# A change to a kernel

A Trainium2 kernel in raw Bass. Each change is traced through the code before it is run; then its result is given, and at the end why.

## The inputs

From the reference program:

~~~python
kernel_name = 'mk_conv_attn_hybrid_d2_conv_nchw256_r4_ddac19'
~~~

The reference program's inputs, by name, type and shape:

~~~text
x: float32 [4, 64, 56, 56]
L0_conv_w1c: float32 [32, 64]
L0_conv_b1c: float32 [32]
L0_conv_w2c: float32 [32, 64]
L0_conv_b2c: float32 [32]
L0_conv_w3c: float32 [64, 64]
L0_conv_b3c: float32 [64]
L0_conv_bn1_g: float32 [32]
L0_conv_bn1_b: float32 [32]
L0_conv_bn1_m: float32 [32]
L0_conv_bn1_v: float32 [32]
L0_conv_cw1: float32 [32, 32]
L0_conv_bn2_g: float32 [32]
L0_conv_bn2_b: float32 [32]
L0_conv_bn2_m: float32 [32]
L0_conv_bn2_v: float32 [32]
L0_conv_cw2: float32 [8, 32]
L0_conv_cw2_b: float32 [8]
L1_attn_att_w: float32 [192]
L1_attn_z_w: float32 [64, 128]
L1_attn_z_b: float32 [64]
L1_attn_r_w: float32 [64, 128]
L1_attn_r_b: float32 [64]
L1_attn_f_w: float32 [64, 128]
L1_attn_f_b: float32 [64]
L1_ffn_Wg: float32 [64, 8]
L1_ffn_bg: float32 [8]
L1_ffn_W1: float32 [8, 64, 256]
L1_ffn_b1: float32 [8, 256]
L1_ffn_W2: float32 [8, 256, 64]
L1_ffn_b2: float32 [8, 64]
~~~

## The kernel

This version passes the check below. Parts that the changes do not touch are left out, as marked.

~~~python
from contextlib import ExitStack
import numpy as np
import concourse.bass as bass
from concourse import mybir
F32 = mybir.dt.float32
F16 = mybir.dt.float16
ALU = mybir.AluOpType
ACT = mybir.ActivationFunctionType
AX = mybir.AxisListType
B, C, H, W = 4, 64, 56, 56
PIX = H * W
PAIRS = B // 2
K, PAD = 7, 3
HP, WP = H + 2 * PAD, W + 2 * PAD
CR = 32
NH, SP = 8, 8
NQ = 4
ROWS = 8
CH = ROWS * W
NCH = H // ROWS
STEPS = 2 * K
# ... lines 22 to 25 left out
BANK = 512
EPS = 1e-5
def taps(j):
    return j // 2, NQ * (j % 2), NQ if j % 2 == 0 else K - NQ
# ... lines 30 to 35 left out
CONV_COLS, CONV_N = columns([
    ("w1", PAIRS * 128), ("w2", PAIRS * 128), ("w3", 2 * PAIRS * 128), ("cw1", 128), ("cw2", 32),
    ("pair_mean", 128), ("tap_in", 32), ("rot1", 128), ("rot2", 128), ("tap_sum_all", 128),
# ... lines 39 to 42 left out
def conv_prepare(nc, x, consts, tok_c, cst, tok, x1, x2p, x3st, x3_dram, x3_sent):
    with ExitStack() as ctx:
        def sb(name, shape, dt=F32):
            return ctx.enter_context(nc.sbuf_tensor(name, shape, dt))
        def sem(name):
            return ctx.enter_context(nc.semaphore(name))
# ... lines 49 to 57 left out
        half = sb("cp_half", [128, 2])
# ... lines 59 to 80 left out
        def mat(name, i=0, n=128):
            a = CONV_COLS[name][0] + i * n
            return cst[:, a:a + n]
        with nc.Block() as block:
# ... lines 85 to 98 left out
            def _(pool):
                pool.wait_ge(var_ready, 1)
                pool.tensor_tensor(bnv[:, :], bnv[:, :], half[:, :], ALU.pow).then_inc(rstd_ready, 1)
                pool.wait_ge(var_ready, 2)
                pool.tensor_tensor(rstd[:, :], var[:, :], half[:, :], ALU.pow).then_inc(rstd_ready, 1)
            @block.vector
            def _(v):
# ... lines 106 to 111 left out
                v.tensor_copy(half[:, 0:1], vec("mhalf"))
                v.tensor_copy(half[:, 1:2], vec("mhalf"))
# ... lines 114 to 116 left out
                link(v.tensor_tensor(tmp[:, 0:1], vec("g1"), bnv[:, 0:1], ALU.mult))
                link(v.tensor_tensor(tmp[:, 1:2], vec("g2"), bnv[:, 1:2], ALU.mult))
                link(v.tensor_tensor(tmp[:, 2:3], vec("b1"), vec("m1"), ALU.subtract))
                link(v.scalar_tensor_tensor(out=tmp[:, 2:3], in0=tmp[:, 2:3], scalar=tmp[:, 0:1],
                                            in1=vec("t1"), op0=ALU.mult, op1=ALU.add))
                link(v.tensor_tensor(tmp[:, 3:4], vec("b2"), tmp[:, 0:1], ALU.mult))
                link(v.tensor_tensor(vec("m2"), vec("m2"), tmp[:, 1:2], ALU.mult))
                link(v.tensor_tensor(vec("t2"), vec("t2"), vec("m2"), ALU.subtract))
                v.tensor_scalar(cwt[:, :], mat("cw1"), tmp[:, 1:2], None, ALU.mult).then_inc(bn_ready, 1)
                v.wait_ge(cw_turned, 1)
                v.tensor_copy(mat("cw1"), psx[:, 1, 0, 0:128]).then_inc(cw_copied, 1)
# ... lines 128 to 134 left out
                link(v.tensor_tensor(mom[:, :, 0], mv[:, :, 0], mv[:, :, 0], ALU.mult))
# ... lines 136 to 139 left out
                link(v.tensor_tensor(var[:, :], gm[:, :, 0], gm[:, :, 0], ALU.mult))
# ... lines 141 to 143 left out
                for t in range(PAIRS):
                    v.tensor_scalar(xn[:, t, :], xin[:, t, :], gm[:, t, 0:1], rstd[:, t:t + 1],
                                    ALU.subtract, ALU.mult).then_inc(xn_ready, 1)
# ... lines 147 to 161 left out
            def _(act):
# ... lines 163 to 165 left out
                for k in range(NCH):
# ... lines 167 to 171 left out
                    act.activation(x2v[:, rows, PAD:PAD + W], ps[:, 1, :].rearrange("p (r c) -> p r c", c=W),
                                   ACT.Identity, bias=tmp[:, 3:4], scale=tmp[:, 0:1]).then_inc(evac_done, 1)
                    for s in range(2):
                        x3v = x3st[:, s, 0:PADDED].rearrange("p (r c) -> p r c", c=WP)
                        act.activation(x3v[:, rows, PAD:PAD + W],
                                       ps[:, 2 + s, :].rearrange("p (r c) -> p r c", c=W), ACT.Identity,
                                       bias=vec("b3b" if s else "b3a")).then_inc(evac_done, 1)
            @block.tensor
            def _(pe):
                pe.wait_ge(c_in, 16)
                pe.wait_ge(bn_ready, 1)
                pe.transpose(psx[:, 1, 0, 0:128], cwt[:, :], mat("ident")).then_inc(cw_turned, 1)
                pe.wait_ge(moments, 1)
                pe.matmul(psx[:, 0, 0, 0:4], mat("pair_mean"), mom[:, :, :].rearrange("p t m -> p (t m)"),
                          start=True, stop=True).then_inc(grouped, 1)
                for k in range(NCH):
# ... lines 188 to 191 left out
                    for o, name, i in ((0, "w1", 0), (1, "w2", 0), (2, "w3", 0), (3, "w3", PAIRS)):
                        for t in range(PAIRS):
# ... lines 194 to 196 left out
                            ins = pe.matmul(psx[part, k % 2, o, 0:CH], mat(name, i + t)[:, part],
                                            xn[:, t, k * CH:(k + 1) * CH], start=True, stop=True,
                                            tile_position=(0, 64 * t))
                    ins.then_inc(conv_done, 1)
def conv_main(nc, x, cst, front, win, x3_dram, x3_sent, conv_out, tres_in, last_in, early_added):
    with ExitStack() as ctx:
# ... lines 203 to 206 left out
        def sem(name):
            return ctx.enter_context(nc.semaphore(name))
        QCH = CH // NQ
        EXT = QCH // 2
        ND, RING = 3, 18
        diff = sb("cm_diff", [128, ND, NQ, CH])
        hid = sb("cm_hid", [128, 2, B, CH])
        lg = sb("cm_lg", [128, RING, CH])
        prod = sb("cm_prod", [128, 2, NQ, CH + EXT])
        top = sb("cm_top", [128, 2, CH])
        topb = sb("cm_topb", [128, CH])
        rden_q = sb("cm_rden_q", [128, 2, EXT])
        rden_d = sb("cm_rden_d", [128, NQ, QCH])
        rden = sb("cm_rden", [128, CH])
        cout = sb("cm_cout", [128, 2, CH])
        ps_hid = psum("cm_ps_hid", [128, B, BANK])
        ps_lg = psum("cm_ps_lg", [128, BANK])
        ps_acc = psum("cm_ps_acc", [128, 2, BANK])
        ps_ev = psum("cm_ps_ev", [128, BANK])
        sub_done = sem("cm_sub_done")
        relu_done = sem("cm_relu_done")
        hid_done = sem("cm_hid_done")
# ... lines 229 to 235 left out
        ev_done = sem("cm_ev_done")
        ext_done = sem("cm_ext_done")
        win_in = [sem(f"cm_win_in{a}") for a in range(2)]
        prod_done = sem("cm_prod_done")
        acc_done = sem("cm_acc_done")
        acc_out = sem("cm_acc_out")
        rden_done = sem("cm_rden_done")
        rden_placed = sem("cm_rden_placed")
        wide_done = sem("cm_wide_done")
        wide_out = sem("cm_wide_out")
# ... lines 246 to 259 stand in the diff
        def vec(name):
            a = CONV_COLS["vec"][0] + VEC[name]
            return cst[:, a:a + 1]
        def step_at(T, d):
# ... lines 264 to 291 stand in the diff
            return win[:, c % 2, 4 * hs:4 * hs + 4, dy * WP:(dy + ROWS) * WP] \
                .rearrange("p s (r c) -> p s r c", c=WP)[:, :, :, x0:x0 + W]
        def lane_bias(s):
            return vec("cw2b" if taps(s % STEPS)[2] == NQ else "cw2b3")
        tres, xa = tokens_of_front(front), second_window(win)
        with nc.Block() as block:
            @block.sync
            def _(sp):
# ... lines 300 to 303 left out
                for i in range(NCH + 2):
                    if i < NCH:
                        if i >= 2:
                            sp.wait_ge(prod_done, (i - 1) * 2 * STEPS)
                        for b in range(B):
                            src = bass.AP(tensor=x3_dram.tensor, offset=b * NH * SP * STAGE + i * (ROWS * WP),
                                          ap=[[1, NQ], [SP * STAGE, NH], [STAGE, SP], [1, WIN]])
                            sp.dma_start(win[32 * b:32 * b + 32, i % 2, :, :], src).then_inc(win_in[i % 2], 16)
                    if i >= 2:
                        c = i - 2
                        sp.wait_ge(out_done, c + 1)
                        for r in range(4):
                            dst = bass.AP(tensor=conv_out.tensor, offset=r * PIX + c * CH,
                                          ap=[[C * PIX, B], [SP * PIX, NH], [4 * PIX, 2], [1, CH]])
                            sp.dma_start(dst, cout[32 * r:32 * r + 32, :, :]).then_inc(out_sent, 16)
                        sp.wait_ge(out_sent, (c + 1) * 64)
                    if i == NCH:
                        sp.wait_ge(sub_done, N)
                        sp.wait_ge(hid_done, N)
                        sp.wait_ge(prod_done, (NCH - 1) * 2 * STEPS)
# ... lines 324 to 330 left out
            def _(pool):
                def sub(s):
                    c, k = divmod(s, STEPS)
                    dy, x0, n = taps(k)
                    if s >= ND:
                        pool.wait_ge(hid_done, s - ND + 1)
                    a = bass.AP(tensor=front, offset=c * CH, ap=[[PIX + PADDED, 128], [0, n], [1, CH]])
                    b = bass.AP(tensor=front, offset=c * (ROWS * WP) + PIX + dy * WP + x0,
                                ap=[[PIX + PADDED, 128], [1, n], [WP, ROWS], [1, W]])
                    pool.tensor_tensor(diff[:, s % ND, 0:n, :].rearrange("p n (r c) -> p n r c", c=W),
                                       a.rearrange("p n (r c) -> p n r c", c=W), b, ALU.subtract).then_inc(sub_done, 1)
                def shift(s):
                    c, k = divmod(s, STEPS)
                    if k == 0:
                        pool.wait_ge(top_done, 2 * c + 2)
# ... lines 346 to 367 stand in the diff
                    pool.tensor_tensor(tres[:, t, early], tres[:, t, early], xa[:, t, early],
                                       ALU.add).then_inc(early_added, 1)
            @block.vector
            def _(v):
                def running(s):
                    c, k = divmod(s, STEPS)
                    v.wait_ge(logit_out, s + 1)
# ... lines 375 to 383 left out
                def across(c, turn):
                    v.wait_ge(rot_done, 2 * c + turn + 1)
                    if turn == 1 and c >= 1:
                        v.wait_ge(shift_done, c * STEPS)
                    v.tensor_tensor(topb[:, :] if turn else top[:, c % 2, :], ps_lg[:, 0:CH], top[:, c % 2, :],
                                    ALU.max).then_inc(top_done, 1)
                def product(s, hs):
                    c, k = divmod(s, STEPS)
                    if by_pool(s, hs):
# ... lines 393 to 402 stand in the diff
                v.memset(rden_d[:, :, :], 0.0).then_inc(lanes_done, 1)
                for T in TURNS:
                    c = chunk_at(T, MUL_D)
                    if c is not None:
                        v.wait_ge(wide_out, c + 1)
                        v.tensor_tensor(cout[:, :, :], cout[:, :, :],
                                        rden[:, :].unsqueeze(1).broadcast_to([128, 2, CH]),
                                        ALU.mult).then_inc(out_done, 1)
                    c = chunk_at(T, WIDE_D)
                    if c is not None:
                        v.wait_ge(acc_out, c + 1)
                        v.reciprocal(rden_q[:, :, :], rden_q[:, :, :]).then_inc(rden_done, 1)
                    if step_at(T, 2) is not None:
                        running(T - 2)
                    if step_at(T, SUM_D) is not None:
                        product(T - SUM_D, 0)
                    for turn, d in ((1, SECOND_TURN), (0, FIRST_TURN)):
# ... lines 420 to 427 stand in the diff
                    n = taps(s % STEPS)[2]
                    act.wait_ge(sub_done, s + 1)
                    act.activation(diff[:, s % ND, 0:n, :], diff[:, s % ND, 0:n, :], ACT.Relu).then_inc(relu_done, 1)
                def hidden(s):
                    n = 32 * taps(s % STEPS)[2]
                    act.wait_ge(hid_done, s + 1)
                    if s >= 2:
                        act.wait_ge(logit_done, s - 1)
                    act.activation(hid[0:n, s % 2, :, :], ps_hid[0:n, :, 0:CH], ACT.Relu,
                                   bias=vec("t2")[0:n]).then_inc(hrelu_done, 1)
                def logits(s):
                    act.wait_ge(logit_done, s + 1)
                    act.activation(lg[:, s % RING, :], ps_lg[:, 0:CH], ACT.Identity,
                                   bias=lane_bias(s)).then_inc(logit_out, 1)
# ... lines 442 to 459 stand in the diff
                        act.wait_ge(out_sent, c * 64)
                    act.copy(rden_q[:, :, :], ps_acc[:, :, CH:CH + EXT])
                    act.copy(cout[:, :, :], ps_acc[:, :, 0:CH]).then_inc(acc_out, 1)
                def place(c):
                    act.wait_ge(rden_done, c + 1)
                    if c == 0:
                        act.wait_ge(lanes_done, 2)
                    else:
                        act.wait_ge(wide_done, c)
                    for q in range(NQ):
                        part = slice(32 * q, 32 * q + 32)
                        ins = act.copy(rden_d[part, q, :], rden_q[part, :, :].rearrange("p h n -> p (h n)"))
                    ins.then_inc(rden_placed, 1)
                def widened(c):
                    act.wait_ge(wide_done, c + 1)
                    if c >= 1:
# ... lines 476 to 489 stand in the diff
                    if c is not None:
                        widened(c)
                    c = chunk_at(T, OUT_D)
                    if c is not None:
# ... lines 494 to 499 stand in the diff
                    n = taps(s % STEPS)[2]
                    if s >= 1:
                        pe.wait_ge(hrelu_done, s)
                    pe.wait_ge(relu_done, s + 1)
                    for q in range(n):
                        for b in range(B):
                            rows = slice(32 * b, 32 * b + 32)
                            ins = pe.matmul(ps_hid[32 * q:32 * q + 32, b, 0:CH], mat("cw1")[rows, 32 * b:32 * b + 32],
                                            diff[rows, s % ND, q, :], start=True, stop=True,
                                            tile_position=(32 * b, 32 * q))
                    ins.then_inc(hid_done, 1)
                def logits(s):
                    c, k = divmod(s, STEPS)
# ... lines 513 to 519 left out
                    for b in range(B):
                        ins = pe.matmul(ps_lg[32 * b:32 * b + 32, 0:CH], mat("cw2", 32), hid[:, s % 2, b, :],
                                        start=True, stop=True, tile_position=(0, 32 * b))
                    ins.then_inc(logit_done, 1)
                def rotate(c, turn):
                    pe.wait_ge(run_done, min(N, (c + 1) * STEPS + turn))
                    if turn == 1:
                        pe.wait_ge(top_done, 2 * c + 1)
                    pe.matmul(ps_lg[:, 0:CH], mat("rot1" if turn else "rot2"), top[:, c % 2, :], start=True,
                              stop=True).then_inc(rot_done, 1)
                def widen(c, T):
                    pe.wait_ge(run_done, min(N, T - 1))
                    pe.wait_ge(rden_placed, c + 1)
                    pe.matmul(ps_lg[:, 0:CH], mat("tap_sum_all"), rden_d[:, :, :].rearrange("p q n -> p (q n)"),
                              start=True, stop=True).then_inc(wide_done, 1)
# ... lines 535 to 557 stand in the diff
                        if c is not None:
                            rotate(c, turn)
                    c = chunk_at(T, WIDE_D)
                    if c is not None:
# ... lines 562 to 569 stand in the diff
GROUP = 4
NG = -(-NT // GROUP)
E, HID = 8, 256
HT = E * HID // 128
EP = E // 2
BACK = 13
TOK_COLS, TOK_N = columns([
# ... lines 577 to 591 left out
def attention(nc, tok, tres, xa, xhat, xT, xs, vh, vl, wa, attn, early_added, last_in, t1_dram, in_t, rden_dram):
    with ExitStack() as ctx:
# ... lines 594 to 597 left out
        def sem(name):
            return ctx.enter_context(nc.semaphore(name))
        QT = 4
        HALF_KEYS = (NT - 1) // 2 * TT
        KEYS = HALF_KEYS // 4
        PARTS = 8
# ... lines 604 to 619 left out
        rden = sb("at_rden", [128, CH])
# ... lines 621 to 677 left out
        def mat(name, i=0, n=128):
            a = TOK_COLS[name][0] + i * n
            return tok[:, a:a + n]
# ... lines 681 to 685 left out
        def prob_of(s):
            return prob_last[:, :].unsqueeze(1) if s == SL - 1 else prob[:, s % NP, :, :]
        def steps(eng, body):
            assert NCH % 2 == 1
            for b in range(B):
                body(b, 0, b * NCH, b % 2)
                body(b, 1, b * NCH + 1, (b + 1) % 2)
                with eng.Fori(0, (NCH - 3) // 2) as pair:
# ... lines 694 to 704 left out
        def rough_range(b, q):
            if b == B:
                return range(0)
            first = QT * PARTS
            per = (MAXIMA - first) // (NCH - 1)
            return range(first + per * (q - 1) if q else 0, first + per * q)
        def top_tiles(q):
            first = -(-q * CH // TT)
            return range(first, min(NT, -(-(q + 1) * CH // TT)))
# ... lines 714 to 735 left out
        def group_columns(g):
            tiles = group_tiles(g)
            return slice(tiles[0] * TT, tiles[0] * TT + sum(tile_tokens(n) for n in tiles))
        def first_bank(k):
            return ps_s[:, k % 4 // 2, k % 2, 0:CH]
        with nc.Block() as block:
            @block.sync
            def _(sp):
# ... lines 744 to 747 left out
                def stack(t):
# ... lines 749 to 759 left out
                    for i in range(2):
                        b = 2 * t + i
                        for half in range(2):
                            keys = slice(half * HALF_KEYS, (half + 1) * HALF_KEYS)
                            sp.dma_start(xs[64 * half:64 * half + C - 1, b, 0:HALF_KEYS],
                                         hi[t][64 * i:64 * i + C - 1, keys]).then_inc(spread[b], 16)
                            sp.dma_start(xs[64 * half:64 * half + 64, b, HALF_KEYS:2 * HALF_KEYS],
# ... lines 767 to 778 left out
                def denominators(m, k, n):
                    sp.wait_ge(sums_out, n + 1)
                    for a in range(2):
                        sp.dma_start(halves[:, a, :],
                                     stage[64 * a + C - 1:64 * a + C, n % 2, :]
                                     .rearrange("p (a n) -> p a n", n=DN)).then_inc(gathered, 16)
                    sp.dma_start(moved_half[sum_rows(m), n % 2, :],
                                 stage[sum_rows(m + 1), n % 2, :]).then_inc(half_in, 16)
                    sp.wait_ge(inverted, n + 1)
                    sp.dma_start(rden_dram.rearrange("o (a n) -> (o a) n", n=DN), den[:, :]).then_inc(rden_sent, 16)
                    sp.wait_ge(rden_sent, (n + 1) * 16)
                    if n > 0:
                        sp.wait_ge(divided, n + 2)
                    sp.dma_start(rden[:, :], rden_dram.broadcast_to([128, CH])).then_inc(rden_in, 16)
                stack(0)
                for i in range(B * NCH):
                    if i >= 2:
                        denominators(*divmod(i - 2, NCH), i - 2)
# ... lines 797 to 802 left out
                for i in range(B * NCH - 2, B * NCH):
                    denominators(*divmod(i, NCH), i)
# ... lines 805 to 807 left out
            def _(pool):
# ... lines 809 to 818 left out
                def finish(m, k, n, par):
# ... lines 820 to 826 left out
                    pool.tensor_tensor(at, at, rden[sum_rows(m), :], ALU.mult).then_inc(divided, 1)
# ... lines 828 to 832 left out
            def _(pe):
                def turn(t, g):
# ... lines 835 to 840 left out
                    for n in group_tiles(g):
                        w = tile_tokens(n)
                        ins = pe.matmul(turn_bank(t, g)[0:w, (n % GROUP) * 128:(n % GROUP) * 128 + 128],
                                        tres[:, t, n * TT:n * TT + w], mat("centre"), start=True, stop=True)
                    ins.then_inc(turned, 1)
                def turn_back(t, g):
# ... lines 847 to 849 left out
                    elif g >= 2:
                        pe.wait_ge(back_out, t * NG + g - 1)
                    for n in group_tiles(g):
                        w = tile_tokens(n)
                        ins = pe.transpose(back_bank(t, g)[:, (n % GROUP) * TT:(n % GROUP) * TT + w],
                                           xT[0:w, t, n, :], mat("ident")[0:w, 0:w])
                    ins.then_inc(back, 1)
                def project(b, k, bank):
                    image = slice(64 * (b % 2), 64 * (b % 2) + 64)
                    for copy in range(2):
                        ins = pe.matmul(bank[64 * copy:64 * copy + 64, :], proj[image, :], xhat[image, b // 2, columns_of(k)],
                                        start=True, stop=True, tile_position=(64 * (b % 2), 64 * copy))
                    ins.then_inc(v_done, 1)
                def rough_scores(b, q, i, j):
                    e = rough_range(b, q)[j]
                    a, part = divmod(e, PARTS)
                    kb, half = divmod(part, 2)
                    if j >= RB:
                        pe.wait_ge(rough_max, b * MAXIMA + e - RB + 1)
                    elif j == TURN_BANK and i > 0:
                        pe.wait_ge(top_half, i)
                    elif j == PROJECT_BANK and i > 0 and before(b, q, 1)[0] < B - 1:
                        pe.wait_ge(vl_done, i + NCH)
                    w = query_rows(a)
                    rows = slice(64 * half, 64 * half + 64)
                    queries = vh[rows, b, a * TT:a * TT + w]
                    ins = pe.matmul(ps_m[0:w, j % RB, 0:KEYS], queries, xs[rows, b, kb * KEYS:(kb + 1) * KEYS],
                                    start=True, stop=True, tile_position=(64 * half, 0))
                    if part == PARTS - 2:
                        ins = pe.matmul(ps_m[0:w, j % RB, KEYS:KEYS + LAST], queries, xs[rows, b, 2 * HALF_KEYS:PIX],
                                        start=True, stop=True, tile_position=(64 * half, 0))
                    ins.then_inc(rough_done, 1)
                def scores(m, k, n, par, s, part):
# ... lines 883 to 885 left out
                    if s == SL - 1:
                        half = vl if part else vh
                        ins = pe.matmul(bank[0:LAST, 0, :], xs[:, m, 2 * HALF_KEYS:PIX], half[:, m, columns_of(k)],
                                        start=(part == 0), stop=(part == 1))
                    else:
                        for h, half in enumerate((vh, vl)):
                            for a in range(2):
                                rows = slice(64 * a, 64 * a + 64)
                                at = part * HALF_KEYS + s * TT
                                ins = pe.matmul(bank[:, a, :], xs[rows, m, at:at + TT], half[rows, m, columns_of(k)],
                                                start=(part + h == 0), stop=(part + h == 2), tile_position=(64 * a, 0))
                    if part == 1:
                        ins.then_inc(score_done, 1)
                def sums(m, n, s, a):
                    if a == 0:
                        if s == 0 and isinstance(n, int) and n == 0:
                            pe.wait_ge(prob_zero, 1)
                        elif s == 0:
                            pe.wait_ge(sums_out, n)
                        pe.wait_ge(exp_done, n * SL + s + 1)
                    t = tiles(s)[a]
                    i = m % 2
                    ins = pe.matmul(ps_a[64 * a:64 * a + 64, 0:CH], xT[:, m // 2, t, 64 * i:64 * i + 64],
                                    prob_of(s)[:, a, :], start=(s == 0), stop=(s + a == SL - 1), tile_position=(0, 64 * a))
                    if a == len(tiles(s)) - 1:
                        ins.then_inc(sum_done, 1)
                pe.matmul(ps_s[:, 0, 0, 0:3 * C], mat("drop"), mat("wa", 0, 3 * C), start=True, stop=True)
                pe.matmul(ps_s[:, 0, 1, 0:1], mat("drop"), vec("wb"), start=True, stop=True).then_inc(folded, 1)
# ... lines 914 to 926 left out
                def body(b, q, i, par):
# ... lines 928 to 938 left out
                    for s in range(SL):
                        if attend and s >= LAG + 1 and (s % 2 == 1 or s == SL - 1):
                            for back in range(s - LAG - s % 2, s - LAG + 1):
                                for a in range(len(tiles(back))):
                                    sums(m, i - 1, back, a)
# ... lines 944 to 961 left out
                        if b < B and s == turn_at(q):
                            count = len(top_tiles(q))
                            pe.wait_ge(top_done, i + 1)
                            pe.transpose(ps_m[0:count, TURN_BANK, 0:TT], mtop[:, 0:count],
                                         mat("ident")).then_inc(top_turned, 1)
# ... lines 967 to 974 left out
            def _(act):
# ... lines 976 to 979 left out
                def body(b, q, i, par):
# ... lines 981 to 983 left out
                    for s in range(SL):
                        if step != (0, 0):
# ... lines 986 to 995 left out
                            act.activation(prob_of(s)[0:w, 0:a, :], ps_s[0:w, (s + 1 - par) % 2, 0:a, 0:CH],
                                           ACT.Exp).then_inc(exp_done, 1)
# ... lines 998 to 1037 left out
            def _(v):
# ... lines 1039 to 1063 left out
                def normalize(t, g):
                    at = by_row(xT[:, t, :, :], g)
                    v.wait_ge(rstd_done, t * NG + g + 1)
                    v.tensor_tensor(at, at, rstd[0:group_rows(g), t, rows(g)].unsqueeze(2).broadcast_to(list(at.shape)),
                                    ALU.mult).then_inc(normed, 1)
# ... lines 1069 to 1074 left out
                def second_half(t):
                    v.wait_ge(hi_done, NG + t)
                    v.scalar_tensor_tensor(out=lo[t], in0=xhat[:, t, :], scalar=vec("keep"), in1=hi[t],
                                           op0=ALU.mult, op1=ALU.subtract).then_inc(split, 1)
# ... lines 1079 to 1109 left out
                def invert(n):
# ... lines 1111 to 1113 left out
                    v.reciprocal(den[:, :], den[:, :]).then_inc(inverted, 1)
                def body(b, q, i, par):
# ... lines 1116 to 1137 left out
                    if b < B:
# ... lines 1139 to 1145 left out
                        v.tensor_scalar(mrow[0:count, :], ps_m[0:count, TURN_BANK, 0:TT], -1.0, None,
                                        ALU.mult).then_inc(top_half, 1)
# ... lines 1148 to 1150 left out
                last = B * NCH - 1
                block_out(last, last % 2)
                invert(last)
def gates_and_experts(nc, tok, ffn_c, wa, xhat, xT, attn, tres, in_t, t1_dram, out):
    with ExitStack() as ctx:
        def sb(name, shape, dt=F32):
            return ctx.enter_context(nc.sbuf_tensor(name, shape, dt))
        def sem(name):
            return ctx.enter_context(nc.semaphore(name))
        R = NT * 2
# ... lines 1161 to 1177 left out
        lg = sb("ge_lg", [128, R, E])
# ... lines 1179 to 1256 left out
        def mat(name, i=0, n=128):
            cols, tile = (FFN_COLS, ffn) if name in FFN_COLS else (TOK_COLS, tok)
            a = cols[name][0] + i * n
            return tile[:, a:a + n]
# ... lines 1261 to 1284 left out
        with nc.Block() as block:
# ... lines 1286 to 1309 left out
            def _(pe):
                def gate_input(n):
# ... lines 1312 to 1318 left out
                    for i in range(2):
                        part = slice(64 * i, 64 * i + 64)
                        ins = pe.matmul(gate_bank(n)[part, 0:CH], mat("wx", 2 * j + i, C)[part, :],
                                        xhat[part, t, columns_of(k)], start=True, stop=False,
                                        tile_position=(64 * i, 64 * i))
                    ins.then_inc(input_done, 1)
                def gate_sums(n):
                    (t, k), j = divmod(n // 3, NCH), n % 3
                    pe.wait_ge(input_done, n + 1)
                    for i in range(2):
                        part = slice(64 * i, 64 * i + 64)
                        other = slice(64 - 64 * i, 128 - 64 * i)
                        ins = pe.matmul(gate_bank(n)[part, 0:CH], wa[other, j * C:(j + 1) * C],
                                        attn[other, 2 * t + 1, columns_of(k)], start=False, stop=True,
                                        tile_position=(64 - 64 * i, 64 * i))
# ... lines 1334 to 1468 left out
                def fold(b, u):
                    i = b % 2
                    pe.wait_ge(sum_done, u * 3 + 3)
                    pe.matmul(ps_t[64 * i:64 * i + 64, 0:CH], mat("fold", 0, C), total[:, 1, :], start=True,
                              stop=True, tile_position=(0, 64 * i)).then_inc(total_done, 1)
# ... lines 1474 to 1482 left out
            def _(act):
# ... lines 1484 to 1519 left out
                for i in range(FRONT):
# ... lines 1521 to 1527 left out
                    if i == 4:
                        act.wait_ge(ffn_in, 16)
                        act.copy(w1h[:, :], mat("w1", 0, E * HID)).then_inc(cast, 1)
                    if i == 5:
                        act.copy(spread16[:, :], mat("spread", 0, 2 * EP * 128)).then_inc(cast, 1)
# ... lines 1533 to 1551 left out
                def body(b, k, u, before):
                    for j in range(HT):
# ... lines 1554 to 1557 left out
                        act.activation(hid[:, j % NHB, :], hidden_bank(j)[:, 0:CH], ACT.Gelu,
                                       bias=mat("b1", n, 1)).then_inc(gelu_done, 1)
# ... lines 1560 to 1564 left out
            def _(v):
# ... lines 1566 to 1570 left out
                def residual_of_gates(t, k):
# ... lines 1572 to 1579 left out
                    v.scalar_tensor_tensor(out=tres[:, t, at], in0=r, scalar=0.5, in1=tres[:, t, at],
                                           op0=ALU.mult, op1=ALU.add).then_inc(used, 1)
# ... lines 1582 to 1591 left out
                def normalize(t, g):
                    at = by_row(xT[:, t, :, :], g)
                    v.wait_ge(rstd_done, t * NG + g + 1)
                    v.tensor_tensor(at, at, rstd[0:group_rows(g), rows_of(g)].unsqueeze(2).broadcast_to(list(at.shape)),
                                    ALU.mult).then_inc(normed, 1)
# ... lines 1597 to 1626 left out
                def weights(t):
# ... lines 1628 to 1632 left out
                    v.tensor_tensor(lg[:, :, :], one1[:, :, :], eq[:, :, :], ALU.add).then_inc(w_done, 1)
# ... lines 1634 to 1641 left out
                for i in range(FRONT):
# ... lines 1643 to 1650 left out
                    if i == BACK_D + 1:
                        v.wait_ge(cast, 1)
                        v.tensor_tensor(w1l[:, :], mat("w1", 0, E * HID), w1h[:, :], ALU.subtract).then_inc(w1l_done, 1)
# ... lines 1654 to 1698 left out
                def body(b, k, u, before):
                    for ep in range(EP):
# ... lines 1701 to 1710 left out
                        v.scalar_tensor_tensor(out=part[:, ep, :], in0=out_bank(b, k, ep)[:, 0:CH], scalar=mat("b2", ep, 1),
                                               in1=wide[:, :], op0=ALU.add,
                                               op1=ALU.mult).then_inc(part_done, 1)
# ... lines 1714 to 1816 left out
def build(nc, x, conv_c, tok_c, ffn_c, out):
# ... lines 1818 to 1821 left out
    with ExitStack() as whole:
# ... lines 1823 to 1844 left out
        with nc.sbuf_tensor("attn", [128, B, PIX], F32) as attn:
            with nc.sbuf_tensor("vh", [128, B, PIX], F16) as vh, nc.sbuf_tensor("vl", [128, B, PIX], F16) as vl:
# ... lines 1847 to 1911 left out
~~~

## The check

Each version is built for the chip and then run in the instruction-level simulator with its race detector on. The run must end, and the outputs must be finite and agree with the reference within bounds. A version can fail by a data race, a semaphore race, a deadlock, NaN or inf, wrong values, a read of memory that it has not written, or a refusal by the build. The simulator fills memory that was never written with NaN and refuses most reads of bytes that still belong to an earlier tile. The race detector takes semaphore waits and drains, with what follows from them, as order. Queue order serves between TensorE's matmuls and transposes, except in the row-tile case below; on another engine it does not order a compute instruction's write after an earlier compute instruction's read, whatever the distance. It also counts as data races, when nothing orders them, two engines on one PSUM bank and 32-partition quadrant, reads included; two matmuls from different row tiles of one tiling mode into one bank and quadrant; and two Pool instructions in which different Q7 cores both read or both write the same 16 partitions, the cores being counted from each operand's start partition. A wait on an engine's compute instruction covers its earlier compute instructions. Most reads of SBUF or PSUM bytes last written under another tensor's name are refused, padding included.

## Change 1, to the kernel above

~~~diff
--- before.py
+++ after.py
@@ -246,14 +246,18 @@
         out_done = sem("cm_out_done")
         out_sent = sem("cm_out_sent")
         lanes_done = sem("cm_lanes_done")
+        last_ev_done = sem("cm_last_ev_done")
         flat_ev_done = sem("cm_flat_ev_done")
         pool_prod_done = sem("cm_pool_prod_done")
+        den_done = sem("cm_den_done")
+        last_rden_done = sem("cm_last_rden_done")
         N = NCH * STEPS
         SHIFT_D, SUM_D = 17, 18
         LAST = STEPS - 1
         FIRST_TURN, SECOND_TURN = LAST + 2, LAST + 3
         OUT_D, WIDE_D, MUL_D = LAST + SUM_D + 1, LAST + SUM_D + 2, LAST + SUM_D + 3
-        TURNS = range(-1, N - STEPS + MUL_D + 1)
+        POOL_LATE, AHEAD = 2, 2
+        TURNS = range(-1, N + SUM_D + POOL_LATE + 1)
         def mat(name, n=128):
             a = CONV_COLS[name][0]
             return cst[:, a:a + n]
@@ -264,28 +268,30 @@
             return T - d if 0 <= T - d < N else None
         def chunk_at(T, d):
             c, k = divmod(T - d, STEPS)
-            return c if k == 0 and 0 <= c < NCH else None
+            return c if k == 0 and 0 <= c < (NCH - 1 if d in (OUT_D, WIDE_D, MUL_D) else NCH) else None
         D0 = N - STEPS
-        SHIFTS_AHEAD = 6
-        spare = diff[:, :, :, :].rearrange("p d q n -> p (d q n)")[:, 0:2 * NQ * (CH + EXT)] \
+        spare = diff[:, :, :, :].rearrange("p d q n -> p (d q n)")[:, 0:2 * NQ * CH] \
             .rearrange("p (h q n) -> p h q n", h=2, q=NQ)
         def by_pool(s, hs):
-            return s >= D0 and (2 * (s - D0) + hs) % 3 == 1
-        def pool_halves(s, hs):
-            return sum(by_pool(t, h) for t in range(D0, N) for h in range(2) if (t, h) <= (s, hs))
-        def vector_halves(s, hs):
-            return 2 * s + hs + 1 - pool_halves(s, hs)
-        def halves_of(s):
-            return spare if s >= D0 and (s - D0) % 2 == 0 else prod
+            return s >= D0 and (s - D0) % 2 == 0 and hs == 1
+        def drain_turn(s, hs):
+            return s + SUM_D + hs + (POOL_LATE if by_pool(s, hs) else 0)
+        last_halves = sorted(((s, hs) for s in range(D0, N) for hs in range(2)),
+                             key=lambda half: (drain_turn(*half), by_pool(*half), -half[1]))
+        pool_halves = [half for half in last_halves if by_pool(*half)]
+        vector_halves = [half for half in last_halves if not by_pool(*half)]
+        def summed(half):
+            return 2 * D0 + last_halves.index(half) + 1
         def wide_ev(s):
             return ps_hid[:, s % B, 0:CH] if s >= D0 else ps_ev[:, 0:CH]
-        def halves_free(eng, s, hs):
-            if s == D0:
-                eng.wait_ge(hid_done, N)
-            elif s > D0:
-                eng.wait_ge(acc_done, 2 * (s - 2) + hs + 1)
-            elif s >= 1:
-                eng.wait_ge(acc_done, 2 * (s - 1) + hs + 1)
+        def product_of(s, hs):
+            if s < D0:
+                return prod[:, hs, :, 0:CH]
+            if by_pool(s, hs):
+                return spare[:, pool_halves.index((s, hs)) % 2, :, :]
+            return prod[:, vector_halves.index((s, hs)) % 2, :, 0:CH]
+        def products_ready(s, hs):
+            return 2 * D0 + vector_halves.index((s, hs)) + 1 if s >= D0 else 2 * s + hs + 1
         def window_of(s, hs):
             c, k = divmod(s, STEPS)
             dy, x0, _ = taps(k)
@@ -346,22 +352,25 @@
                     pool.tensor_tensor(lg[:, s % RING, :], lg[:, s % RING, :], topb[:, :],
                                        ALU.subtract).then_inc(shift_done, 1)
                 def product(s, hs):
-                    c = s // STEPS
+                    c, n = s // STEPS, pool_halves.index((s, hs))
                     pool.wait_ge(win_in[c % 2], 64 * (c // 2 + 1))
-                    pool.wait_ge(flat_ev_done, pool_halves(s, hs))
-                    halves_free(pool, s, hs)
+                    pool.wait_ge(flat_ev_done, s - D0 + 1)
+                    if n >= 2:
+                        pool.wait_ge(acc_done, summed(pool_halves[n - 2]))
+                    else:
+                        pool.wait_ge(hid_done, N)
                     ev = lg[:, s % RING, :].unsqueeze(1).broadcast_to([128, 4, CH])
-                    pool.tensor_tensor(halves_of(s)[:, hs, :, 0:CH].rearrange("p s (r c) -> p s r c", c=W),
+                    pool.tensor_tensor(product_of(s, hs).rearrange("p s (r c) -> p s r c", c=W),
                                        ev.rearrange("p s (r c) -> p s r c", c=W), window_of(s, hs),
                                        ALU.mult).then_inc(pool_prod_done, 1)
-                for T in range(-1, N + SHIFT_D + SHIFTS_AHEAD):
+                ahead = 6
+                for T in range(-1, N + SHIFT_D + ahead):
                     if step_at(T, -1) is not None:
                         sub(T + 1)
                     if step_at(T, SHIFT_D) is not None:
                         shift(T - SHIFT_D)
-                    for hs in range(2):
-                        if by_pool(T - SHIFT_D - SHIFTS_AHEAD, hs):
-                            product(T - SHIFT_D - SHIFTS_AHEAD, hs)
+                    if by_pool(T - SHIFT_D - ahead, 1):
+                        product(T - SHIFT_D - ahead, 1)
                 early = slice(0, PIX - CH)
                 for t in range(PAIRS):
                     pool.wait_ge(tres_in[t], 32)
@@ -393,10 +402,19 @@
                         return
                     if k == 0 and hs == 0:
                         v.wait_ge(win_in[c % 2], 64 * (c // 2 + 1))
-                    v.wait_ge(ev_done, s + 1)
-                    halves_free(v, s, hs)
+                    if s >= D0:
+                        v.wait_ge(last_ev_done, s - D0 + 1)
+                    else:
+                        v.wait_ge(ev_done, s + 1)
+                    n = vector_halves.index((s, hs)) if s >= D0 else None
+                    if s >= D0 and n >= 2:
+                        v.wait_ge(acc_done, summed(vector_halves[n - 2]))
+                    elif s >= D0:
+                        v.wait_ge(acc_done, 2 * (D0 - 1) + n + 1)
+                    elif s >= 1:
+                        v.wait_ge(acc_done, 2 * (s - 1) + hs + 1)
                     ev = wide_ev(s).unsqueeze(1).broadcast_to([128, 4, CH])
-                    v.tensor_tensor(halves_of(s)[:, hs, :, 0:CH].rearrange("p s (r c) -> p s r c", c=W),
+                    v.tensor_tensor(product_of(s, hs).rearrange("p s (r c) -> p s r c", c=W),
                                     ev.rearrange("p s (r c) -> p s r c", c=W), window_of(s, hs),
                                     ALU.mult).then_inc(prod_done, 1)
                 v.memset(hid[96:128, 1, :, :], 0.0).then_inc(lanes_done, 1)
@@ -420,8 +438,17 @@
                         c = chunk_at(T, d)
                         if c is not None:
                             across(c, turn)
+                    if T == N - 1 + SUM_D:
+                        v.wait_ge(den_done, STEPS)
+                        v.wait_ge(out_done, NCH - 1)
+                        v.reciprocal(rden[:, :], ps_ev[:, 0:CH]).then_inc(last_rden_done, 1)
                     if step_at(T, SUM_D) is not None:
                         product(T - SUM_D, 1)
+                v.wait_ge(acc_done, 2 * N)
+                v.wait_ge(out_sent, (NCH - 1) * 64)
+                v.wait_ge(last_rden_done, 1)
+                v.tensor_tensor(cout[:, :, :], ps_acc[:, :, 0:CH], rden[:, :].unsqueeze(1).broadcast_to([128, 2, CH]),
+                                ALU.mult).then_inc(out_done, 1)
             @block.scalar
             def _(act):
                 def front_relu(s):
@@ -442,18 +469,20 @@
                 def exp_wide(s):
                     act.wait_ge(shift_done, s + 1)
                     if s >= D0 + B:
-                        act.wait_ge(prod_done, vector_halves(s - B, 1))
+                        act.wait_ge(prod_done, products_ready(s - B, 1 if (s - D0) % 2 else 0))
                     elif 1 <= s < D0:
                         act.wait_ge(prod_done, 2 * s)
-                    act.activation(wide_ev(s), lg[:, s % RING, :], ACT.Exp).then_inc(ev_done, 1)
+                    act.activation(wide_ev(s), lg[:, s % RING, :], ACT.Exp) \
+                        .then_inc(last_ev_done if s >= D0 else ev_done, 1)
+                def exp_flat(s):
+                    act.wait_ge(last_ev_done, s - D0 + 1)
+                    act.activation(lg[:, s % RING, :], lg[:, s % RING, :], ACT.Exp).then_inc(flat_ev_done, 1)
                 def exp_ext(s):
-                    halves_free(act, s, 1)
-                    act.activation(halves_of(s)[:, :, :, CH:CH + EXT],
+                    if s >= 1:
+                        act.wait_ge(acc_done, 2 * s)
+                    act.activation(prod[:, :, :, CH:CH + EXT],
                                    lg[:, s % RING, :].rearrange("p (r h n) -> p h r n", h=2, n=EXT),
                                    ACT.Exp).then_inc(ext_done, 1)
-                    if by_pool(s, 0) or by_pool(s, 1):
-                        act.wait_ge(ext_done, s + 1)
-                        act.activation(lg[:, s % RING, :], lg[:, s % RING, :], ACT.Exp).then_inc(flat_ev_done, 1)
                 def sums_out(c):
                     act.wait_ge(acc_done, (c + 1) * 2 * STEPS)
                     if c >= 1:
@@ -476,14 +505,14 @@
                         act.wait_ge(out_done, c)
                     act.copy(rden[:, :], ps_lg[:, 0:CH]).then_inc(wide_out, 1)
                 for T in TURNS:
-                    if step_at(T, SUM_D) is not None:
+                    if step_at(T, SUM_D) is not None and T - SUM_D < D0:
                         exp_wide(T - SUM_D)
                     if step_at(T, -1) is not None:
                         front_relu(T + 1)
                     c = chunk_at(T, WIDE_D)
                     if c is not None:
                         place(c)
-                    if step_at(T, SUM_D) is not None:
+                    if step_at(T, SUM_D) is not None and T - SUM_D < D0:
                         exp_ext(T - SUM_D)
                     if step_at(T, 0) is not None:
                         hidden(T)
@@ -494,6 +523,9 @@
                         sums_out(c)
                     if step_at(T, 1) is not None:
                         logits(T - 1)
+                    if step_at(T, SUM_D - AHEAD) is not None and T - SUM_D + AHEAD >= D0:
+                        exp_wide(T - SUM_D + AHEAD)
+                        exp_flat(T - SUM_D + AHEAD)
             @block.tensor
             def _(pe):
                 def hidden(s):
@@ -535,23 +567,35 @@
                     pe.wait_ge(wide_out, c + 1)
                 def sums(s, hs):
                     c, k = divmod(s, STEPS)
-                    if hs == 0:
-                        if k == 0 and c >= 1:
-                            pe.wait_ge(acc_out, c)
+                    if k == 0 and hs == 0 and c >= 1:
+                        pe.wait_ge(acc_out, c)
+                    if by_pool(s, hs):
+                        pe.wait_ge(pool_prod_done, pool_halves.index((s, hs)) + 1)
+                    else:
+                        pe.wait_ge(prod_done, products_ready(s, hs))
+                    if s < D0:
                         pe.wait_ge(ext_done, s + 1)
-                    if by_pool(s, hs):
-                        pe.wait_ge(pool_prod_done, pool_halves(s, hs))
+                        first, last = k == 0, k == STEPS - 1
                     else:
-                        pe.wait_ge(prod_done, vector_halves(s, hs))
+                        same = [half for half in last_halves if half[1] == hs]
+                        first, last = (s, hs) == same[0], (s, hs) == same[-1]
                     for r in range(4):
-                        ins = pe.matmul(ps_acc[32 * r:32 * r + 32, hs, 0:CH + EXT], mat("tap_in", 32),
-                                        halves_of(s)[:, hs, r, :], start=(k == 0), stop=(k == STEPS - 1),
-                                        tile_position=(0, 32 * r))
+                        moving, n = (prod[:, hs, r, :], CH + EXT) if s < D0 else (product_of(s, hs)[:, r, :], CH)
+                        ins = pe.matmul(ps_acc[32 * r:32 * r + 32, hs, 0:n], mat("tap_in", 32), moving,
+                                        start=first, stop=last, tile_position=(0, 32 * r))
                     ins.then_inc(acc_done, 1)
+                def denominators(s):
+                    if s == D0:
+                        pe.wait_ge(prod_done, 2 * D0)
+                    pe.wait_ge(flat_ev_done, s - D0 + 1)
+                    for r in range(4):
+                        ins = pe.matmul(ps_ev[32 * r:32 * r + 32, 0:CH], mat("tap_in", 32), lg[:, s % RING, :],
+                                        start=(s == D0), stop=(s == N - 1), tile_position=(0, 32 * r))
+                    ins.then_inc(den_done, 1)
                 for T in TURNS:
                     if step_at(T, 0) is not None:
                         hidden(T)
-                    if step_at(T, SUM_D + 1) is not None:
+                    if step_at(T, SUM_D + 1) is not None and T - SUM_D - 1 < D0:
                         sums(T - SUM_D - 1, 1)
                     for turn, d in ((1, SECOND_TURN), (0, FIRST_TURN)):
                         c = chunk_at(T, d)
@@ -562,8 +606,13 @@
                         widen(c, T)
                     if step_at(T, 1) is not None:
                         logits(T - 1)
-                    if step_at(T, SUM_D) is not None:
+                    if step_at(T, SUM_D) is not None and T - SUM_D < D0:
                         sums(T - SUM_D, 0)
+                    for s, hs in last_halves:
+                        if drain_turn(s, hs) == T:
+                            sums(s, hs)
+                    if step_at(T, SUM_D) is not None and T - SUM_D >= D0:
+                        denominators(T - SUM_D)
 TT = 128
 NT = -(-PIX // TT)
 LAST = PIX - (NT - 1) * TT
~~~

### Trace

1. Hunks, in order.
- Semaphores `last_ev_done`, `den_done`, `last_rden_done` are added. `TURNS` ends at N+SUM_D+POOL_LATE = 118, as before (84+34 = 118).
- `chunk_at` drops chunk 6 for OUT_D, WIDE_D, MUL_D. `spare` is re-cut from `diff`. `by_pool` takes hs=1 of even steps. `last_halves`, `product_of`, `products_ready` are new.
- Pool: product waits and slots. Vector: product waits, a late reciprocal of `ps_ev`, a final multiply from `ps_acc`.
- Scalar: `exp_wide` two turns earlier for s>=84, new `exp_flat`, `exp_ext` only for s<84.
- Tensor: `sums` reordered for the last chunk, `denominators` into `ps_ev`.

2. Constants: NCH=7, STEPS=14, N=98, D0=84, SUM_D=18, OUT_D/WIDE_D/MUL_D=32/33/34, CH=448, EXT=56. Sorting by `drain_turn` gives: 102 (84,0); 103 (85,0); 104 (85,1),(86,0); 105 (87,0), Pool (84,1); 106 (87,1),(88,0); 107 (89,0), Pool (86,1); up to 116 (97,1); 117 Pool (96,1). All 28 fall within turn 118, so `acc_done` reaches 168+28 = 196 = 2N.

3. Does Vector issue in `vector_halves` order? Turn T issues (T-18,0), then (T-18,1) unless Pool's: (84,0),(85,0),(85,1),(86,0),(87,0),(87,1),(88,0). The list is the same, because `-half[1]` puts (85,1) before (86,0). `products_ready` therefore counts true completions.

4. Product slots. Vector n=0 writes `prod[:,0]`, waiting on acc_done 167, which is (83,0). n=1 waits on 168, which is (83,1); `sums(83,1)` is issued at turn 102 ahead of the `last_halves` loop. n=2 waits on `summed((84,0))` = 169. Each wait names the reader of the slot being overwritten.

5. Pool slots. `spare` takes 2*4*448 = 3584 of the 3*4*448 = 5376 elements of `diff`. n=0 and n=1 wait `hid_done` N, after which no matmul reads `diff`; the relu and subtraction writes precede that through `relu_done` and `sub_done`. n=2, (88,1), waits for the sum of (84,1). Window and flat weights come from `win_in` and `flat_ev_done` s-83. Pool reads only SBUF, over all 128 partitions.

6. Early `exp_wide(84)` at Scalar turn 100: does it overwrite `ps_hid` bank 0 while hidden(97) is still being read? It waits on `shift_done` 85. That shift waits on top_done 14, which follows rot_done, run_done 98, and logit_out 98 from Scalar's `logits(97)`, issued after its `hidden(97)`. A wait on a compute instruction covers that engine's earlier compute instructions, so the read is ordered. PE's writes are behind the `hid_done` wait in `hidden(97)`.

7. Bank reuse: `exp_wide(88)` waits `products_ready(84,0)` = 169; `exp_wide(89)` waits (85,1). The even step's second half reads `lg`, not PSUM, so hs=0 is its last wide reader. Four banks rotate; Vector and Scalar never hold the same bank unordered. The Trainium skill's PSUM page makes any two engines on one bank and quadrant an error, reads included; these waits meet that.

8. `exp_wide(84)` now issues before `exp_wide(83)`. Can the count confuse a consumer? The separate `last_ev_done` keeps `ev_done` counting 0..83 in order. Vector uses `last_ev_done` s-83 for s>=84.

9. `exp_flat` overwrites `lg` in place. The exp_wide read is ordered by `act.wait_ge(last_ev_done, s - D0 + 1)`; the Pool shift by exp_wide's shift wait. Slots 84..97 mod 18 are distinct, so no later logits write meets them.

10. `denominators(84)` starts in `ps_ev`, formerly written by Scalar and read by Vector. `pe.wait_ge(prod_done, 2 * D0)` covers all 168 reads, and each read followed its exp. Four column tiles each start once in their own quadrant and stop at s=97. All 128 partitions by 448 columns are written.

11. Is the denominator in the right layout? `tap_in` reduces 32b+8q+h to 32 rows, and each quadrant r receives those same rows, as the numerators in `ps_acc[32r:...]` do. Both banks hs share r, so `rden` broadcast over hs matches. The values are finite, because the logits are shifted by the maximum.

12. Accumulation starts: hs=0 starts at (84,0), hs=1 at (85,1); stops are (97,0) and Pool (96,1). (84,0) waits acc_out 6 before either bank is touched, and it is the first of the reordered sums on PE. The numerators now write 448 columns; the EXT columns are no longer read.

13. Deadlock near turn 100: Scalar's `exp_wide(84)` needs Vector's `across(6,1)` at turn 100, behind product(82,0), which needs `exp_wide(82)`, issued earlier in Scalar turn 100. PE's rotate sits behind sums(81,1), whose product is at Vector turn 99. No cycle. Turns 102–103: `sums_out(5)` needs acc_done 168 from turn 102; place, widen and widened follow from rden_done 6.

14. Deadlock later: Pool (84,1) comes after shift(90), needing flat 1 only. Vector (89,0) waits for (87,1), behind that Pool half on PE; nothing Pool needs depends on (89,0). `exp_wide(93)` waits (89,1), which waits (88,0), also available. Pool (88,1) needs flat(88), hence product (84,0), and the sum of (84,1). Everything points to earlier turns.

15. The late reciprocal at Vector turn 115 sits between (97,0) and (97,1). PE reaches `denominators(97)` after (97,0) and Pool (94,1), neither needing (97,1); flat(97) needs (93,1). den_done 14 arrives. `out_done` 6 was incremented at MUL turn 104 and orders the old `rden` read; the wide_out wait of that multiply ordered Scalar's write.

16. Final multiply: acc_done 196, out_sent 6*64 = 384, last_rden_done 1. Sync at i=7 sends c=5 once out_done is 6, so 384 is reachable; c=6's DMAs need out_done 7 and cannot fill the count early. One PSUM input and one SBUF input is legal for VectorE. Sync's last pass meets out_done 7.

17. Removed parts: chunk 6 no longer issues sums_out, place, widen, widened or the MUL multiply; no printed wait expects seven of them. `exp_ext` keeps its old wait, acc_done 2s. Lines 324–330 and 513–519 are left out; whether they depend on the old helpers cannot be seen.

18. Weighing: no printed fault remains. The riskiest access is the accumulation into `ps_ev`, closed by `pe.wait_ge(prod_done, 2 * D0)` and, on the reading side, `v.wait_ge(den_done, STEPS)`. The forecast is a pass, with the residual risk in unseen lines.

Verdict before the run: it passes the check (chance of passing: 84 in 100).

### Result

The version passed the check. It also gave the right result on a Trainium2 chip.

## Why change 1 passed

A near version deadlocked:

~~~text
DeadlockException: Deadlock detected!
simulate(): machine quiescent with 22 timeline(s) still parked — deadlock:
  Core 0: ACT waits for an instruction of its own.
  The program has branches, so an instruction said to be still to come may never run.
  Core 0: ACT is stuck at I-2805 (Activation, kernel.py:474): cm_ev_done (Sem136) is 84 and must be >= 85. ACT I-2808 (Activation, kernel.py:471) would add 1, but comes 2 instructions after this wait, on the same engine; 13 more instructions would add to it.
[cut]
~~~

From that version to this one:

~~~diff
--- before.py
+++ after.py
@@ -247,4 +247,5 @@
         out_sent = sem("cm_out_sent")
         lanes_done = sem("cm_lanes_done")
+        last_ev_done = sem("cm_last_ev_done")
         flat_ev_done = sem("cm_flat_ev_done")
         pool_prod_done = sem("cm_pool_prod_done")
@@ -402,5 +403,8 @@
                     if k == 0 and hs == 0:
                         v.wait_ge(win_in[c % 2], 64 * (c // 2 + 1))
-                    v.wait_ge(ev_done, s + 1)
+                    if s >= D0:
+                        v.wait_ge(last_ev_done, s - D0 + 1)
+                    else:
+                        v.wait_ge(ev_done, s + 1)
                     n = vector_halves.index((s, hs)) if s >= D0 else None
                     if s >= D0 and n >= 2:
@@ -469,7 +473,8 @@
                     elif 1 <= s < D0:
                         act.wait_ge(prod_done, 2 * s)
-                    act.activation(wide_ev(s), lg[:, s % RING, :], ACT.Exp).then_inc(ev_done, 1)
+                    act.activation(wide_ev(s), lg[:, s % RING, :], ACT.Exp) \
+                        .then_inc(last_ev_done if s >= D0 else ev_done, 1)
                 def exp_flat(s):
-                    act.wait_ge(ev_done, s + 1)
+                    act.wait_ge(last_ev_done, s - D0 + 1)
                     act.activation(lg[:, s % RING, :], lg[:, s % RING, :], ACT.Exp).then_inc(flat_ev_done, 1)
                 def exp_ext(s):
~~~

The change makes Scalar issue the last chunk's wide exponentials `AHEAD` = 2 turns early. At turn T = 100 the loop runs `exp_wide(82)` first and `exp_wide(84)` with `exp_flat(84)` last; `exp_wide(83)` comes only at turn 101. A single count would then no longer name one step.

The near version shows that. Its `exp_flat` held `act.wait_ge(ev_done, s + 1)`, which is 85 for s = 84. By then steps 0 to 82 and 84 have added 84. The missing increment, `exp_wide(83)`, stands behind this wait on the same engine. The message agrees: `cm_ev_done` "is 84 and must be >= 85", and I-2808 "would add 1, but comes 2 instructions after this wait". In the hunk that starts at line 469 of the near version, line 474 is the activation of `exp_flat` and line 471 that of `exp_wide`, so I-2805 is `exp_flat(84)` and I-2808 is `exp_wide(83)`. The 1 + 13 increments to come match the 98 - 84 = 14 outstanding.

This version counts steps from `D0` apart, with `.then_inc(last_ev_done if s >= D0 else ev_done, 1)`, and `exp_flat` waits `last_ev_done` >= 1, met by the activation just before it. Vector's wait is split too: with one count, `ev_done` >= 84 for step 83 could be met by step 84.

The rule comes from code and message: a counting wait for s + 1 names step s only while increments come in step order.

The trace in hindsight. The forecast was right. Step 8 decided it: it saw that "`exp_wide(84)` now issues before `exp_wide(83)`" and closed this with the separate semaphore, though it asked only about consumers' counts and did not name the self-wait in `exp_flat`. 

Step 14 is false in three places. "Needing flat 1 only": Pool's (84,1) also waits `win_in` at 256 and `hid_done` at 98. "Everything points to earlier turns": PE's `sums(84,1)` at turn 105 waits for a product that Pool issues at its turn 107; no cycle follows, since that product does not wait on it. "Nothing Pool needs depends on (89,0)" holds for Pool's (84,1) but not in general: Pool's (92,1) waits for the sum of (88,1), which PE issues at turn 109, after the sum of (89,0) at turn 107; that dependence closes no cycle either.

Step 11 rested on the contents of `tap_in`, which are not printed. The doubt in step 17 about left-out lines is settled for the run and the chip by the pass.

To carry over. When some steps of a loop are issued early on one engine, list the actual order of increments on each counting semaphore and test every wait for s + 1 against it, the engine's own waits included.
